# A change to a kernel

A Trainium2 kernel in raw Bass. Each change is traced through the code before it is run; then its result is given, and at the end why.

## The inputs

From the reference program:

~~~python
kernel_name = 'mk_audio_tower_d1_tok_audfeat256_r4_0cbbad'
~~~

The reference program's inputs, by name, type and shape:

~~~text
x: float32 [64, 1, 10240]
L0_tok_conv0_w: float32 [128, 1, 10]
L0_tok_conv0_b: float32 [128]
L0_tok_conv1_w: float32 [128, 128, 8]
L0_tok_conv1_b: float32 [128]
L0_tok_conv2_w: float32 [128, 128, 4]
L0_tok_conv2_b: float32 [128]
L0_tok_conv3_w: float32 [128, 128, 4]
L0_tok_conv3_b: float32 [128]
L0_tok_n0_w: float32 [128]
L0_tok_n0_b: float32 [128]
L0_tok_n1_w: float32 [128]
L0_tok_n1_b: float32 [128]
L0_tok_n2_w: float32 [128]
L0_tok_n2_b: float32 [128]
L0_tok_n3_w: float32 [128]
L0_tok_n3_b: float32 [128]
L0_tok_n4_w: float32 [128]
L0_tok_n4_b: float32 [128]
L0_tok_mlp_w1: float32 [128, 512]
L0_tok_mlp_b1: float32 [512]
L0_tok_mlp_w2: float32 [512, 512]
L0_tok_mlp_b2: float32 [512]
L0_tok_mlp_w3: float32 [512, 1]
L0_tok_mlp_b3: float32 [1]
L0_attn_wq: float32 [1024, 64]
L0_attn_wkv: float32 [128, 64]
L0_attn_wo: float32 [64, 1024]
L0_attn_q_norm_w: float32 [64]
L0_attn_k_norm_w: float32 [64]
L0_ffn_gamma: float32 [64]
L0_ffn_beta: float32 [64]
L0_ffn_Wr: float32 [64, 8]
L0_ffn_br: float32 [8]
L0_ffn_W1: float32 [8, 64, 128]
L0_ffn_b1: float32 [8, 128]
L0_ffn_W2: float32 [8, 128, 64]
L0_ffn_b2: float32 [8, 64]
~~~

## The kernel

This version passes the check below. Parts that the changes do not touch are left out, as marked.

~~~python
from contextlib import ExitStack, contextmanager
import numpy as np
import concourse.bass as bass
from concourse import mybir
F32 = mybir.dt.float32
BF16 = mybir.dt.bfloat16
F32R = mybir.dt.float32r
U32 = mybir.dt.uint32
ALU = mybir.AluOpType
ACT = mybir.ActivationFunctionType
AX_X = mybir.AxisListType.X
B = 64
L = 10240
C = 128
K0, ST0, PAD0 = 10, 5, 3
T0, T1, T2, T3 = 2048, 512, 256, 128
TN = T3 // 2
DMLP = 512
NH, DH = 16, 64
E, HID = 8, 128
# ... lines 21 to 23 left out
QUADS = B // 4
KR = K0 + 1
NG = 8
GR = NG * KR
GC = T0 // NG
# ... lines 29 to 33 left out
def offsets(table):
    at, out = 0, {}
# ... lines 36 to 39 left out
def pipeline(eng, count, stages, unroll=2):
# ... lines 41 to 61 left out
        before = names[:names.index(stage)]
        for m in range(n, -1, -1):
            for s in reversed(before):
                if bank[s] == bank[stage] and 0 <= m - lag[s] < count:
                    return s, i + (m - lag[s] - lo)
            before = names
        return None
    return prev
ORDER_CONV = [
# ... lines 71 to 85 stand in the diff
    return (lambda: eng.tensor_copy(high, x),
            lambda: eng.tensor_tensor(low, x, high.bitcast(F32), ALU.subtract))
def three_passes(pe, out, wh, wl, xh, xl, start, stop):
    pe.matmul(out, wh, xh, start=start, stop=False)
    pe.matmul(out, wh, xl, start=False, stop=False)
    return pe.matmul(out, wl, xh, start=False, stop=stop)
def audio_tower(nc, A, out):
    const_at, n_const = offsets(CONSTS)
    with ExitStack() as ctx:
        def sb(name, shape, dt=F32):
            return ctx.enter_context(nc.sbuf_tensor(name, shape, dt))
        def sem(name):
            return ctx.enter_context(nc.semaphore(name))
        ps = ctx.enter_context(nc.psum_tensor("ps", [128, 8, 512], F32))
        const = sb("const", [128, n_const])
        K = {name: const[:, a:a + n] for name, (a, n) in const_at.items()}
        par = sb("par", [128, len(PARAMS)])
        P_ = {name: par[:, n:n + 1] for n, name in enumerate(PARAMS)}
        mw1 = sb("mw1", [128, DMLP])
        mw2 = sb("mw2", [128, 4, DMLP])
        mcol = sb("mcol", [128, 13])
# ... lines 107 to 116 stand in the diff
        w0h, w0l = (sb(n, [GR, NG, C], F32R) for n in ("w0h", "w0l"))
        w123h, w123l = (sb(n, [128, 16, C], F32R) for n in ("w123h", "w123l"))
        onesr = sb("onesr", [128, 128], F32R)
        wmean = sb("wmean", [128, 16])
        w0mean = sb("w0mean", [GR, NG + 1])
        w0t = sb("w0t", [128, GR])
        gram = sb("gram", [GR, GR])
        bcen = sb("bcen", [128, 3])
        epsc = sb("epsc", [128, 2])
        carrier = sb("carrier", [128, 2])
# ... lines 127 to 133 left out
        w0 = raw.enter_context(nc.sbuf_tensor("w0", [GR, NG + 1, C], F32))
        w123 = raw.enter_context(nc.sbuf_tensor("w123", [128, 16, C], F32))
# ... lines 136 to 140 left out
        with nc.Block() as block:
            @block.sync
            def _(sp):
                sp.dma_start(const[:], A["const"]).then_inc(ld_const, 16)
                sp.dma_start(par[:], A["par"]).then_inc(ld_const, 16)
                sp.dma_start(w0[:], A["w0"]).then_inc(ld_const, 16)
# ... lines 147 to 153 left out
            def _(ve):
# ... lines 155 to 158 left out
                ve.tensor_reduce(w0mean[:], w0[:], AX_X, ALU.add).then_inc(su_v, 1)
                ve.wait_ge(su_v, 3)
                ve.tensor_scalar(w0mean[:], w0mean[:], 1.0 / C, None, ALU.mult).then_inc(su_v, 1)
                ve.wait_ge(su_v, 4)
                ve.tensor_tensor(w0[:], w0[:], w0mean[:].unsqueeze(2).to_broadcast([GR, NG + 1, C]),
                                 ALU.subtract).then_inc(su_v, 1)
                ve.tensor_copy(identb[:], K["ident"]).then_inc(su_v, 1)
                ve.tensor_copy(maskb[:], K["mask"].unsqueeze(1).to_broadcast([128, 4, 128])).then_inc(su_v, 1)
                ve.wait_ge(ld_conv, 16)
                ve.tensor_reduce(wmean[:], w123[:], AX_X, ALU.add).then_inc(su_v, 1)
                ve.wait_ge(su_v, 8)
                ve.tensor_scalar(wmean[:], wmean[:], 1.0 / C, None, ALU.mult).then_inc(su_v, 1)
                ve.wait_ge(su_v, 9)
                ve.tensor_tensor(w123[:], w123[:], wmean[:].unsqueeze(2).to_broadcast([128, 16, C]),
                                 ALU.subtract).then_inc(su_v, 1)
# ... lines 174 to 178 left out
                ve.tensor_tensor(gram[:], ps[0:GR, 2, 0:GR], K["gmask"][0:GR, 0:GR], ALU.mult).then_inc(su_v, 1)
                ve.wait_ge(ld_late, 13 * 16)
                ve.scalar_tensor_tensor(out=wqk[:], in0=qkw[:, 0:DH], scalar=float(DH) ** -0.5,
                                        in1=qkw[:, DH:2 * DH], op0=ALU.mult, op1=ALU.mult).then_inc(su_v, 1)
                high, low = split(ve, w0h[:], w0l[:], w0[:, 0:NG, :])
# ... lines 184 to 186 left out
                high, low = split(ve, w123h[:], w123l[:], w123[:])
# ... lines 188 to 190 left out
                ve.tensor_copy(onesr[:], K["ones"]).then_inc(su_v, 1)
                ve.wait_ge(su_v, 19)
            @block.tensor
            def _(pe):
                pe.wait_ge(ld_const, 48)
                pe.wait_ge(su_v, 5)
                pe.transpose(ps[:, 0, 0:GR], w0[:, NG, :], K["ident"][0:GR, 0:GR]).then_inc(su_p, 1)
                pe.matmul(ps[:, 1, 0:3], K["cmat"], par[:, 0:3], start=True, stop=True).then_inc(su_p, 1)
                pe.wait_ge(su_v, 11)
                pe.matmul(ps[0:GR, 2, 0:GR], w0t[:], w0t[:], start=True, stop=True).then_inc(su_p, 1)
        raw.close()
        V = dict(carrier=carrier, ps=ps, K=K, P=P_, w0h=w0h, w0l=w0l, w123h=w123h, w123l=w123l, onesr=onesr,
# ... lines 203 to 216 left out
                def _(po):
                    po.sem_clear(range(min(numbers), max(numbers) + 1))
        with ExitStack() as tok:
            V["h3"] = tok.enter_context(nc.sbuf_tensor("h3", [128, B * T3], F32))
# ... lines 221 to 223 left out
            V["h4"] = tok.enter_context(nc.sbuf_tensor("h4", [128, B, TN], F32))
# ... lines 225 to 228 left out
def conv_phase(nc, A, V, sem):
    ps, K, P_, epsc, bcen = V["ps"], V["K"], V["P"], V["epsc"], V["bcen"]
    w0h, w0l, w123h, w123l, onesr = (V[n] for n in ("w0h", "w0l", "w123h", "w123l", "onesr"))
    gram, h3 = V["gram"], V["h3"]
    prev = previous(ORDER_CONV, PAIRS)
    with ExitStack() as ctx:
        def sb(name, shape, dt=F32):
            return ctx.enter_context(nc.sbuf_tensor(name, shape, dt))
        x8 = sb("x8", [GR, 2, 2 * GC])
        xh, xl = (sb(n, [GR, 2, 2 * GC], F32R) for n in ("x0h", "x0l"))
# ... lines 239 to 253 left out
        filled = {s: sem("cf_" + s) for s, _, _ in ORDER_CONV}
# ... lines 255 to 258 left out
        s_xh = sem("s_xh")
        s_xl = sem("s_xl")
# ... lines 261 to 281 left out
        with nc.Block() as block:
            @block.sync
            def _(sp):
                def load(i, lo):
                    if lo >= 2:
                        sp.wait_ge(s_xs, i - 1)
                    sp.dma_start(x8[:, lo % 2, :], A["x8"][bass.ds(i * GR, GR), :]).then_inc(ld_x[lo % 2], 16)
                pipeline(sp, PAIRS, [(load, 0)])
            @block.tensor
            def _(pe):
# ... lines 292 to 307 left out
                    def f(i, lo):
                        bank_free(stage, i, lo)
                        pe.wait_ge(s_xl, i + 1)
                        for q in (2 * half, 2 * half + 1):
                            for g in range(2):
                                last = three_passes(pe, ps[:, q, g * GC:(g + 1) * GC], w0h[:, 2 * q + g, :],
                                                    w0l[:, 2 * q + g, :], xh[:, lo % 2, row * GC:(row + 1) * GC],
                                                    xl[:, lo % 2, row * GC:(row + 1) * GC], True, True)
                        last.then_inc(filled[stage], 1)
                    return f
                def conv1(row):
                    stage = "conv1" + "ab"[row]
                    def f(i, lo):
                        bank_free(stage, i, lo)
                        pe.wait_ge(s_pad0[row], i + 1)
                        for t in range(8):
                            a, q = t // 4, t % 4
                            at = q * PH0 + a
# ... lines 326 to 329 left out
                def conv23(stage, hh, hl, w_at, n_out, padded):
                    def f(i, lo):
                        bank_free(stage, i, lo)
                        pe.wait_ge(padded, i + 1)
                        for t in range(4):
                            at = (t % 2) * (n_out + 1) + t // 2
# ... lines 336 to 342 left out
                    def f(i, lo):
                        bank_free("var" + s, i, lo)
                        pe.wait_ge(s_sql[s], i + 1)
                        pe.matmul(bank["var" + s][:, 0:WIDTH[s]], onesr[:], sqh[s][:], start=True, stop=False)
                        pe.matmul(bank["var" + s][:, 0:WIDTH[s]], onesr[:], sql[s][:], start=False,
                                  stop=True).then_inc(filled["var" + s], 1)
# ... lines 349 to 360 left out
                    def f(i, lo):
                        ac.wait_ge(filled[stage], i + 1)
                        if row == 1:
                            ac.wait_ge(s_h0l[f"conv0a{half}"], i + 1)
                        elif lo >= 1:
                            ac.wait_ge(s_h0l[f"conv0b{half}"], i)
                        ac.activation(h0f[:, half, :, :], ps[:, 2 * half:2 * half + 2, :], ACT.Relu, bias=P_["e0"],
                                      scale=P_["g0"]).then_inc(s_h0[stage], 1)
                    return f
                def square(s, stage):
                    def f(i, lo):
                        ac.wait_ge(filled[stage], i + 1)
                        if lo >= 1:
                            ac.wait_ge(s_sql[s], i)
                        ac.activation(sq[s][:], YB[s], ACT.Square, bias=bcen[:, BIAS[s]:BIAS[s] + 1]
                                      ).then_inc(s_sq[s], 1)
                    return f
                def rsqrt(s):
                    def f(i, lo):
                        ac.wait_ge(filled["var" + s], i + 1)
                        if lo >= 1:
                            ac.wait_ge((s_act if s == "3" else s_hl)[s], i)
                        ac.activation(rs[s][:], bank["var" + s][:, 0:WIDTH[s]], ACT.Ln, bias=epsc[:, 0:1],
                                      scale=1.0 / (C - 1)).then_inc(s_ln[s], 1)
                        ac.wait_ge(s_ln[s], i + 1)
                        ac.activation(rs[s][:], rs[s][:], ACT.Exp, scale=-0.5).then_inc(s_rs[s], 1)
# ... lines 387 to 395 left out
                    def f(i, lo):
                        ac.wait_ge(s_yn[s], i + 1)
                        ac.activation(rs[s][:], rs[s][:], ACT.Relu, bias=P_["e" + s[0]], scale=P_["g" + s[0]]
                                      ).then_inc(s_act[s], 1)
# ... lines 400 to 415 left out
            def _(ve):
# ... lines 417 to 421 left out
                def scaled(i, lo):
# ... lines 423 to 426 left out
                    high, low = split(ve, xh[:, lo % 2, :], xl[:, lo % 2, :], xs[:])
# ... lines 428 to 434 left out
                def split0(row, half):
                    stage = "conv0" + "ab"[row] + "01"[half]
                    def f(i, lo):
# ... lines 438 to 442 left out
                        high, low = split(ve, oh, ol, h0f[:, half, :, :])
# ... lines 444 to 447 left out
                def split_sq(s):
                    def f(i, lo):
                        ve.wait_ge(s_sq[s], i + 1)
                        if lo >= 1:
                            ve.wait_ge(filled["var" + s], i)
                        high, low = split(ve, sqh[s][:], sql[s][:], sq[s][:])
                        high().then_inc(s_sqh[s], 1)
                        ve.wait_ge(s_sqh[s], i + 1)
                        low().then_inc(s_sql[s], 1)
                    return f
                def norm(s):
                    def f(i, lo):
                        ve.wait_ge(s_rs[s], i + 1)
                        ve.scalar_tensor_tensor(out=rs[s][:], in0=YB[s], scalar=bcen[:, BIAS[s]:BIAS[s] + 1],
                                                in1=rs[s][:], op0=ALU.add, op1=ALU.mult).then_inc(s_yn[s], 1)
# ... lines 463 to 494 left out
            def _(po):
# ... lines 496 to 500 left out
                def pad0(row):
                    def f(i, lo):
                        po.wait_ge(s_h0l["conv0" + "ab"[row] + "0"], i + 1)
                        po.wait_ge(s_h0l["conv0" + "ab"[row] + "1"], i + 1)
                        for h in (h0h[:, row, :], h0l[:, row, :]):
                            for to, frm in ((0, 1), (PH0, 3 * PH0), (3 * PH0 - 1, PH0 - 1),
                                            (4 * PH0 - 1, 4 * PH0 - 2)):
                                last = copy_edge(h[:, to:to + 1], h[:, frm:frm + 1])
                        last.then_inc(s_pad0[row], 1)
                    return f
                def pad1(i, lo):
                    po.wait_ge(s_hl["1a"], i + 1)
                    po.wait_ge(s_hl["1b"], i + 1)
# ... lines 514 to 517 left out
                def pad2(i, lo):
                    po.wait_ge(s_hl["2"], i + 1)
# ... lines 520 to 523 left out
                stages = {"pad0a": pad0(0), "pad0b": pad0(1), "pad1": pad1, "pad2": pad2}
                pipeline(po, PAIRS, [(stages[s], lag) for s, lag in (
                    ("pad0a", 0), ("pad0b", 0), ("pad2", 2), ("pad1", 1)
                )])
def importance_phase(nc, V, sem):
    ps, K, h3, cs = V["ps"], V["K"], V["h3"], V["cs"]
    mw1, mw2, mcol = V["mw1"], V["mw2"], V["mcol"]
    NT = 4 * T3
    prev = previous(ORDER_MLP, QUADS)
# ... lines 533 to 545 stand in the diff
        with nc.Block() as block:
            @block.tensor
            def _(pe):
                def layer1(m):
                    def f(i, lo):
# ... lines 551 to 558 stand in the diff
                        p = prev(f"m2{m}", i, lo)
# ... lines 560 to 577 stand in the diff
                pipeline(pe, QUADS, [(stages[s], lag) for s, lag, _ in ORDER_MLP])
                pe.wait_ge(s_imp, 1)
                pe.matmul(ps[:, 0, 0:B], K["ones"], imp[:], start=True, stop=True).then_inc(s_tot, 1)
                pe.wait_ge(s_imp, 3)
                pe.matmul(ps[:, 1, 0:B], K["stri"], impn[:], start=True, stop=True)
                pe.matmul(ps[:, 1, B:2 * B], K["tri"], impn[:], start=True, stop=True).then_inc(s_tot, 1)
            @block.scalar
            def _(ac):
# ... lines 586 to 601 stand in the diff
                ac.preload_act_table_set("gelu_and_others")
                pipeline(ac, QUADS, [s for m in range(4) for s in ((gelu1(m), 0), (gelu2(m), 1))])
                ac.wait_ge(filled["m3"], QUADS)
# ... lines 605 to 610 stand in the diff
                ve.reciprocal(rtot[:], ps[:, 0, 0:B]).then_inc(s_imp, 1)
                ve.wait_ge(s_imp, 2)
                ve.scalar_tensor_tensor(out=impn[:], in0=imp[:], scalar=float(TN), in1=rtot[:], op0=ALU.mult,
                                        op1=ALU.mult).then_inc(s_imp, 1)
                ve.wait_ge(s_tot, 2)
                ve.tensor_copy(cs[:], ps[:, 1, 0:2 * B].rearrange("p (k b) -> p k b", k=2)).then_inc(s_cum, 1)
                ve.wait_ge(s_cum, 1)
def pool_phase(nc, V, sem):
    ps, K, P_, epsc = V["ps"], V["K"], V["P"], V["epsc"]
    h3, cs, h4, mv, rstd = V["h3"], V["cs"], V["h4"], V["mv"], V["rstd"]
    prev = previous(ORDER_POOL, PAIRS)
    with ExitStack() as ctx:
        def sb(name, shape, dt=F32):
            return ctx.enter_context(nc.sbuf_tensor(name, shape, dt))
# ... lines 625 to 628 left out
        st = sb("pst", [128, 6])
# ... lines 630 to 632 left out
        xh = sb("xh", [128, 2, C])
# ... lines 634 to 636 left out
        filled = {s: sem("pf_" + s) for s, _, _ in ORDER_POOL}
# ... lines 638 to 640 left out
        s_xh, s_h4, s_st4, s_mv, s_all = (sem("p_" + n) for n in ("xh", "h4", "st4", "mv", "all"))
        read = {"hT": s_hT, "pool": s_xh, "poolT": s_h4}
        with nc.Block() as block:
            @block.tensor
            def _(pe):
# ... lines 646 to 664 left out
                def pool_t(i, lo):
# ... lines 666 to 668 left out
                    pe.wait_ge(s_xh, i + 1)
                    pe.transpose(ps[:, 1, 0:128], xh[:, lo % 2, :], K["ident"]).then_inc(filled["poolT"], 1)
# ... lines 671 to 755 left out
def attention_phase(nc, V, sem):
    ps, K, epsc = V["ps"], V["K"], V["epsc"]
    h4, mv, rstd = V["h4"], V["mv"], V["rstd"]
    wqkv, wo, wqk, identb, maskb = V["wqkv"], V["wo"], V["wqk"], V["identb"], V["maskb"]
    T, QK = C, NH * DH
    prev = previous(ORDER_ATT, B)
    HH = NH // 2
    with ExitStack() as ctx:
        def sb(name, shape, dt=F32):
            return ctx.enter_context(nc.sbuf_tensor(name, shape, dt))
# ... lines 766 to 789 left out
        st = sb("ast", [T, 6])
        mvs = sb("amvs", [T, 2])
        lrs = sb("alrs", [T, B])
        filled = {s: sem("af_" + s) for s, _, _ in ORDER_ATT}
# ... lines 794 to 796 left out
        S = {n: sem("a_" + n) for n in names + tuple(quarters)}
# ... lines 798 to 802 left out
        with nc.Block() as block:
            @block.tensor
            def _(pe):
# ... lines 806 to 815 left out
                    def f(i, lo):
                        bank_free(stage, i, lo)
                        if lo == 0:
                            pe.wait_ge(S["zero"], 3)
                        pe.wait_ge(S["xT"], i + 1)
                        pe.matmul(bank[stage][:, 0:n], xT[:, lo % 2, :], wh[:, at:at + n], start=True, stop=False)
                        pe.matmul(bank[stage][:, 0:n], xT[:, lo % 2, :], wl[:, at:at + n], start=False,
                                  stop=True).then_inc(filled[stage], 1)
                    return f
                def q_t(h):
                    def f(i, lo):
                        bank_free(f"qt{h}", i, lo)
                        pe.wait_ge(S[f"qr{h}"], i + 1)
                        for p in range(4):
                            at = (4 * h + p) * 2 * DH
                            last = pe.transpose(bank[f"qt{h}"][:, p * T:(p + 1) * T], qr[:, at:at + 2 * DH], K["ident"])
                        last.then_inc(filled[f"qt{h}"], 1)
# ... lines 833 to 853 left out
                    def f(i, lo):
                        bank_free(f"pt{q}", i, lo)
                        pe.wait_ge(S[f"pn{q}"], i + 1)
                        for n in range(4):
                            last = pe.transpose(bank[f"pt{q}"][:, n * T:(n + 1) * T], pb[:, lo % 2, 4 * q + n, :],
                                                K["ident"])
                        last.then_inc(filled[f"pt{q}"], 1)
# ... lines 861 to 886 left out
            def _(ve):
                def layer_norm(i, lo):
# ... lines 889 to 895 left out
                    high, low = split(ve, xn[:, lo % 2, 0:DH], xn[:, lo % 2, DH:2 * DH], xf[:])
# ... lines 897 to 905 left out
                    ve.tensor_copy(xT[:, lo % 2, :], bank["xt"][:, 0:T]).then_inc(S["xT"], 1)
# ... lines 907 to 964 left out
                    def f(i, lo):
                        ve.wait_ge(S[f"ex{q}"], i + 1)
                        if lo >= 2:
                            ve.wait_ge(S[f"pn{q}"], i - 1)
                        ve.reciprocal(rc[:, lo % 2, 4 * q:4 * q + 4], sm[:, lo % 2, 4 * q:4 * q + 4]
                                      ).then_inc(S[f"rc{q}"], 1)
                    return f
                def p_copy(q):
                    def f(i, lo):
                        ve.wait_ge(filled[f"pt{q}"], i + 1)
                        if lo >= 1:
                            ve.wait_ge(filled[f"pv{q // 2}"], i)
                        ve.tensor_copy(pT[:, 4 * q:4 * q + 4, :], bank[f"pt{q}"].rearrange("p (h t) -> p h t", h=4)
                                       ).then_inc(S[f"pT{q}"], 1)
# ... lines 979 to 994 left out
                high, low = split(ve, wh[:], wl[:], wqkv[:])
# ... lines 996 to 1013 left out
            def _(ac):
# ... lines 1015 to 1050 left out
                    def f(i, lo):
                        ac.wait_ge(filled[f"qt{h}"], i + 1)
                        if lo >= 2:
                            ac.wait_ge(filled[f"sc{2 * h}"], i - 1)
                            ac.wait_ge(filled[f"sc{2 * h + 1}"], i - 1)
                        ac.activation(qT[:, lo % 2, 4 * h:4 * h + 4, :],
                                      bank[f"qt{h}"].rearrange("p (h t) -> p h t", h=4), ACT.Copy
                                      ).then_inc(S[f"qT{h}"], 1)
                    return f
                def o_copy(h):
                    def f(i, lo):
                        ac.wait_ge(filled[f"pv{h}"], i + 1)
                        if lo >= 1:
                            ac.wait_ge(filled["wo"], i)
                        ac.activation(oT[:, 4 * h:4 * h + 4, :], bank[f"pv{h}"].rearrange("p (h t) -> p h t", h=4),
                                      ACT.Copy).then_inc(S[f"oT{h}"], 1)
# ... lines 1067 to 1073 left out
                ac.wait_ge(S["mv"], B)
                ac.activation(lrs[:], mv[:, :, 1], ACT.Ln, bias=epsc[:, 0:1]).then_inc(S["all"], 1)
# ... lines 1076 to 1079 left out
            def _(po):
                def rotate(part, at, n, products):
                    def f(i, lo):
                        po.wait_ge(S[products], i + 1)
                        if lo >= 1:
                            if part == "k":
                                po.wait_ge(S["kn"], i)
                            else:
                                po.wait_ge(filled[f"qt{part}"], i)
                            po.wait_ge(S["sqa" if part == "0" else "sqb"], i)
# ... lines 1090 to 1092 left out
                def normalize(q):
                    def f(i, lo):
                        po.wait_ge(S[f"rc{q}"], i + 1)
                        p = pb[:, lo % 2, 4 * q:4 * q + 4, :]
                        po.tensor_tensor(p, p, rc[:, lo % 2, 4 * q:4 * q + 4].unsqueeze(2).to_broadcast([T, 4, T]),
                                         ALU.mult).then_inc(S[f"pn{q}"], 1)
                    return f
                def v_pass(i, lo):
                    po.wait_ge(S["v"], i + 1)
                    if lo >= 2:
                        po.wait_ge(filled["pv0"], i - 1)
                        po.wait_ge(filled["pv1"], i - 1)
                    po.tensor_tensor(vs[:, lo % 2, :], vt[:, lo % 2, :], K["ones"][:, 0:DH], ALU.mult
# ... lines 1106 to 1109 left out
                pipeline(po, B, [(stages[s], lag) for s, lag in (
                    ("add1", 2), ("addk", 2), ("pn3", 4), ("pn2", 4), ("pn1", 3), ("add0", 1), ("vp", 3), ("pn0", 3)
                )])
def ffn_phase(nc, V, out, sem):
    ps, K, epsc = V["ps"], V["K"], V["epsc"]
    h4, mv, rstd = V["h4"], V["mv"], V["rstd"]
    fcol, fwr, fbr, fw1, fb1, fw2, fb2 = (V[n] for n in ("fcol", "fwr", "fbr", "fw1", "fb1", "fw2", "fb2"))
    T, NT = C, 4 * C
# ... lines 1118 to 1132 stand in the diff
        idf = sb("fidf", [T, 4, 2])
        df = sb("fdf", [T, 4])
        ex = sb("fex", [T, 4])
        ex1 = sb("fex1", [T, 4])
# ... lines 1137 to 1143 stand in the diff
        with nc.Block() as block:
            @block.tensor
            def _(pe):
                def x_t(i, lo):
                    p = prev("xt", i, lo)
                    if p:
# ... lines 1150 to 1156 stand in the diff
                    if p:
# ... lines 1158 to 1164 stand in the diff
            @block.scalar
            def _(ac):
                ac.preload_act_table_set("natural_log_exp_and_others")
                def rsqrt(i, lo):
                    ac.wait_ge(S["m3"], i + 1)
                    ac.activation(l3[:], m3[:, lo % 2, :, 1], ACT.Ln, bias=epsc[:, 0:1]).then_inc(S["l3"], 1)
                    ac.wait_ge(S["l3"], i + 1)
                    if lo >= 2:
                        ac.wait_ge(S["x2"], i - 1)
                    ac.activation(r3[:, lo % 2, :], l3[:], ACT.Exp, scale=-0.5).then_inc(S["r3"], 1)
                def affine(i, lo):
                    ac.wait_ge(filled["xt"], i + 1)
# ... lines 1177 to 1183 stand in the diff
                    if lo >= 1:
# ... lines 1185 to 1196 stand in the diff
                    if lo >= 2:
                        ve.wait_ge(S["x2"], i - 1)
                    for r in range(4):
                        last = ve.tensor_scalar(xs1[:, lo % 2, r, :],
                                                h4[:, bass.ds(4 * i + r, 1), :].rearrange("p a n -> p (a n)"),
                                                mv[:, bass.ds(4 * i + r, 1), 0:1].rearrange("p a n -> p (a n)"),
                                                rstd[:, bass.ds(4 * i + r, 1)], ALU.subtract, ALU.mult)
                    last.then_inc(S["x1"], 1)
                    ve.wait_ge(S["x1"], i + 1)
                    if lo >= 1:
                        ve.wait_ge(S["m3"], i)
                    for r in range(4):
                        last = ve.bn_stats(st[:, r, :], xs1[:, lo % 2, r, :])
                    last.then_inc(S["st"], 1)
                    ve.wait_ge(S["st"], i + 1)
                    if lo >= 2:
                        ve.wait_ge(S["r3"], i - 1)
                    stand_alone(ve, V)
                    for r in range(4):
                        last = ve.bn_aggr(m3[:, lo % 2, r, :], st[:, r, :])
                    last.then_inc(S["m3"], 1)
                def second_norm(i, lo):
                    ve.wait_ge(S["r3"], i + 1)
# ... lines 1220 to 1226 stand in the diff
                    ve.wait_ge(filled["lg"], i + 1)
                    if lo >= 1:
                        ve.wait_ge(S["idx"], 2 * i)
                    ve.tensor_tensor(lg[:], ps[:, 1, 0:4 * E].rearrange("p (r e) -> p r e", r=4),
                                     fbr[:].unsqueeze(1).to_broadcast([T, 4, E]), ALU.add).then_inc(S["lg"], 1)
                    ve.wait_ge(S["lg"], i + 1)
                    stand_alone(ve, V)
                    for r in range(4):
                        last = ve.max(top[:, r, :], lg[:, r, :])
                    last.then_inc(S["top"], 1)
                    ve.wait_ge(S["top"], i + 1)
                    if lo >= 1:
                        ve.wait_ge(S["ex"], i)
                    ve.tensor_tensor(df[:], top[:, :, 1], top[:, :, 0], ALU.subtract).then_inc(S["df"], 1)
                    for r in range(4):
                        last = ve.max_index(idx[:, r, :], top[:, r, :], lg[:, r, :])
                    last.then_inc(S["idx"], 1)
                    ve.wait_ge(S["idx"], 2 * i + 1)
                    ve.tensor_copy(idf[:], idx[:, :, 0:2]).then_inc(S["idx"], 1)
                def spread(i, lo):
                    ve.wait_ge(S["ex"], i + 1)
                    ve.wait_ge(S["idx"], 2 * i + 2)
                    if lo >= 1:
                        ve.wait_ge(S["wf"], 2 * i)
                    ve.tensor_scalar(ex1[:], ex[:], 1.0, None, ALU.add).then_inc(S["w"], 1)
# ... lines 1252 to 1254 left out
                    ve.tensor_tensor(w12[:, 1, :], w12[:, 0, :], ex[:], ALU.mult).then_inc(S["w"], 1)
                    ve.wait_ge(S["w"], 3 * i + 3)
                    for k in range(2):
                        last = ve.tensor_tensor(hot[:, k, :, :], K["iota8"].unsqueeze(1).to_broadcast([T, 4, E]),
                                                idf[:, :, k:k + 1].to_broadcast([T, 4, E]), ALU.is_equal)
                    last.then_inc(S["wf"], 1)
                    ve.wait_ge(S["wf"], 2 * i + 1)
                    ve.tensor_tensor(hot[:], hot[:], w12[:].unsqueeze(3).to_broadcast([T, 2, 4, E]), ALU.mult
                                     ).then_inc(S["done"], 1)
# ... lines 1264 to 1274 stand in the diff
        yo = sb("fyo", [T, 2, 2, DH])
        filled = {s: sem("ef_" + s) for s, _, _ in ORDER_EXP}
# ... lines 1277 to 1289 stand in the diff
                    def f(i, lo):
                        pe.wait_ge(s_h[e], i + 1)
                        if e == 0 and lo >= 2:
# ... lines 1293 to 1299 stand in the diff
                stages = {**{f"w1{e}": up(e) for e in range(E)}, **{f"w2{e}": down(e) for e in range(E)}}
                pipeline(pe, PAIRS, [(stages[s], lag) for s, lag, _ in ORDER_EXP])
            @block.scalar
            def _(ac):
# ... lines 1304 to 1314 stand in the diff
                pipeline(ac, PAIRS, [(gelu(e), 0) for e in range(E)])
            @block.vector
            def _(ve):
                def bias(i, lo):
                    ve.wait_ge(filled["w27"], i + 1)
                    if lo >= 2:
                        ve.wait_ge(X["yw"], i - 1)
                    ve.tensor_tensor(yb[:, lo % 2, :, :], ps[:, 2 + 2 * (lo % 2):4 + 2 * (lo % 2), :],
                                     fb2[:].unsqueeze(1).to_broadcast([T, 2, E * DH]), ALU.add).then_inc(X["yb"], 1)
# ... lines 1324 to 1336 left out
            def _(po):
                def weigh(i, lo):
                    po.wait_ge(X["yb"], i + 1)
                    if lo >= 2:
                        po.wait_ge(X["ys"], i - 1)
# ... lines 1342 to 1349 left out
            def _(sp):
                def store(i, lo):
                    sp.wait_ge(X["yo"], i + 1)
                    sp.dma_start(out_v[:, bass.ds(2 * i, 2), :], yo[:, lo % 2, :, :]).then_inc(stored[lo % 2], 16)
                pipeline(sp, PAIRS, [(store, 0)])
                for s in stored:
                    sp.wait_ge(s, 16 * (PAIRS // 2))
# ... lines 1357 to 1370 left out
    return np.concatenate([np.asarray(cols[n], np.float32) for n, _ in CONSTS], 1)
# ... lines 1372 to 1378 left out
def kernel(**inputs):
# ... lines 1380 to 1386 left out
    w0 = np.zeros((NG, KR, NG + 1, C), np.float32)
# ... lines 1388 to 1393 left out
    mcol = np.concatenate([a["tok_mlp_b1"].reshape(4, 128).T, a["tok_mlp_b2"].reshape(4, 128).T,
                           a["tok_mlp_w3"].reshape(4, 128).T,
                           np.broadcast_to(a["tok_mlp_b3"].reshape(1, 1), (128, 1))], 1)
    halves = np.concatenate([np.arange(0, DH, 2), np.arange(1, DH, 2)])
    wq = a["attn_wq"].reshape(NH, DH, DH)[:, halves].reshape(NH * DH, DH)
    wkv = a["attn_wkv"]
    arrays = {
        "x8": x8.reshape(PAIRS * GR, 2 * GC),
        "const": shape_constants(),
        "par": par,
        "w0": w0.reshape(GR, NG + 1, C),
        "w123": np.concatenate(taps, 1),
        "mw1": a["tok_mlp_w1"],
        "mw2": a["tok_mlp_w2"].reshape(4, 128, DMLP).transpose(1, 0, 2),
        "mcol": mcol,
# ... lines 1409 to 1418 stand in the diff
    }
    nc = _bacc.Bacc("TRN2", target_bir_lowering=False, num_devices=1)
    A = {}
    for name in list(arrays):
        v = np.ascontiguousarray(arrays.pop(name))
        arrays[f"in_{name}"] = v
        A[name] = nc.dram_tensor(f"in_{name}", v.shape, F32, kind="ExternalInput").ap()
    out = nc.dram_tensor("out", (B, C, TN), F32, kind="ExternalOutput").ap()
# ... lines 1427 to 1429 left out
~~~

## The check

Each version is built for the chip and then run in the instruction-level simulator with its race detector on. The run must end, and the outputs must be finite and agree with the reference within bounds. A version can fail by a data race, a semaphore race, a deadlock, NaN or inf, wrong values, a read of memory that it has not written, or a refusal by the build. The simulator fills memory that was never written with NaN and refuses most reads of bytes that still belong to an earlier tile.

## Change 1, to the kernel above

~~~diff
--- before.py
+++ after.py
@@ -71,15 +71,14 @@
     ("conv1a", 2, "ya"), ("statu", 0, "aux"), ("var3", 5, "var"), ("conv0a1", 1, "y0b"), ("statv", 0, "var"),
     ("conv1b", 2, "yb"), ("conv0b0", 1, "y0a"), ("var1a", 2, "var"), ("conv0b1", 1, "y0b"),
     ("var1b", 2, "var"), ("conv2", 3, "aux"), ("conv3", 4, "yb"), ("conv0a0", 0, "y0a"), ("var2", 3, "var")]
-ORDER_MLP = [("m10", 0, "z0"), ("m20", 1, "w0"), ("m11", 0, "z1"), ("m21", 1, "w1"), ("m12", 0, "z0"),
-             ("m22", 1, "w2"), ("m13", 0, "z1"), ("m23", 1, "w3"), ("m3", 2, "imp")]
+ORDER_MLP = [("m10", 1, "z0"), ("m20", 2, "w0"), ("m11", 1, "z1"), ("m21", 2, "w1"), ("m12", 1, "z0"),
+             ("m22", 2, "w2"), ("m13", 1, "z1"), ("m23", 2, "w3"), ("m3", 3, "imp")]
 ORDER_POOL = [("hT", 0, "h"), ("pool", 1, "p"), ("poolT", 2, "t")]
 ORDER_ATT = [("q0", 1, "m1"), ("pt3", 4, "p1"), ("pt2", 4, "p0"), ("kt", 2, "m1"), ("kv", 1, "m0"), ("qt0", 1, "m1"),
              ("pv0", 4, "m0"), ("sc0", 2, "s0"), ("xt", 0, "m1"), ("q1", 1, "m0"), ("sc1", 2, "s1"), ("sc2", 2, "s2"),
              ("sc3", 2, "s3"), ("pv1", 4, "m0"), ("qt1", 1, "m1"), ("pt0", 3, "p0"), ("pt1", 3, "p1"), ("wo", 4, "m0")]
 ORDER_ROUTE = [("xt", 1, "a"), ("lg", 2, "b")]
-ORDER_EXP = [("w10", 0, "h0"), ("w27", 1, "y")] + [
-    s for e in range(1, E) for s in ((f"w1{e}", 0, f"h{e % 2}"), (f"w2{e - 1}", 0, "y"))]
+ORDER_EXP = [s for e in range(E) for s in ((f"w1{e}", 0, f"h{e % 4}"), (f"w2{(e - 3) % E}", int(e < 3), "y"))]
 def stand_alone(ve, V):
     ve.tensor_copy(V["carrier"][:, 1:2], V["carrier"][:, 0:1])
 def split(eng, high, low, x):
@@ -107,10 +106,10 @@
         wqkv = sb("wqkv", [2 * DH, NH * DH + 2 * DH])
         wo = sb("wo", [128, NH // 2, DH])
         qkw = sb("qkw", [128, 2 * DH])
-        fcol = sb("fcol", [64, 2])
+        fcol = sb("fcol", [2 * DH, 2])
         fwr = sb("fwr", [DH, E])
         fbr = sb("fbr", [128, E])
-        fw1 = sb("fw1", [DH, E, HID])
+        fw1 = sb("fw1", [2 * DH, E, HID])
         fb1 = sb("fb1", [HID, E])
         fw2 = sb("fw2", [HID, E, DH])
         fb2 = sb("fb2", [128, E * DH])
@@ -533,13 +532,22 @@
     with ExitStack() as ctx:
         def sb(name, shape, dt=F32):
             return ctx.enter_context(nc.sbuf_tensor(name, shape, dt))
-        z1 = sb("z1", [128, 2, 4, NT])
+        w1h, w1l = (sb(n, [128, DMLP], F32R) for n in ("mw1h", "mw1l"))
+        w2h, w2l = (sb(n, [128, 4, DMLP], F32R) for n in ("mw2h", "mw2l"))
+        xh, xl = (sb(n, [128, 2, NT], F32R) for n in ("mxh", "mxl"))
+        z1f = sb("z1f", [128, 4, NT])
+        z1h, z1l = (sb(n, [128, 2, 4, NT], F32R) for n in ("z1h", "z1l"))
         z2 = sb("z2", [128, 2, 4, NT])
+        acc = sb("acc", [128, 4, NT])
         imp = sb("imp", [128, B])
         impn = sb("impn", [128, B])
         rtot = sb("rtot", [128, B])
         filled = {s: sem("mf_" + s) for s, _, _ in ORDER_MLP}
         s_z1 = [sem(f"s_z1{m}") for m in range(4)]
+        s_w, s_xh, s_xl = sem("s_w"), sem("m_xh"), sem("m_xl")
+        s_zh = [sem(f"s_zh{m}") for m in range(4)]
+        s_zl = [sem(f"s_zl{m}") for m in range(4)]
+        s_acc = [sem(f"s_acc{m}") for m in range(4)]
         s_z2 = [sem(f"s_z2{m}") for m in range(4)]
         s_sig, s_imp, s_tot, s_cum = sem("s_sig"), sem("s_imp"), sem("s_tot"), sem("s_cum")
         read = {**{f"m1{m}": s_z1[m] for m in range(4)}, **{f"m2{m}": s_z2[m] for m in range(4)}}
@@ -551,8 +559,10 @@
                         p = prev(f"m1{m}", i, lo)
                         if p:
                             pe.wait_ge(read[p[0]], p[1] + 1)
-                        pe.matmul(ps[:, m % 2, :], mw1[:, m * 128:(m + 1) * 128], h3[:, bass.ds(i * NT, NT)],
-                                  start=True, stop=True).then_inc(filled[f"m1{m}"], 1)
+                        pe.wait_ge(s_xl, i + 1)
+                        at = slice(m * 128, (m + 1) * 128)
+                        three_passes(pe, ps[:, m % 2, :], w1h[:, at], w1l[:, at], xh[:, lo % 2, :], xl[:, lo % 2, :],
+                                     True, True).then_inc(filled[f"m1{m}"], 1)
                     return f
                 def layer2(m):
                     def f(i, lo):
@@ -560,18 +570,18 @@
                         if p:
                             pe.wait_ge(read[p[0]], p[1] + 1)
                         if m == 0:
-                            pe.wait_ge(s_z1[3], i + 1)
+                            pe.wait_ge(s_zl[3], i + 1)
+                        at = slice(m * 128, (m + 1) * 128)
                         for k in range(4):
-                            last = pe.matmul(ps[:, 2 + m, :], mw2[:, k, m * 128:(m + 1) * 128], z1[:, lo % 2, k, :],
-                                             start=(k == 0), stop=(k == 3))
+                            last = three_passes(pe, ps[:, 2 + m, :], w2h[:, k, at], w2l[:, k, at],
+                                                z1h[:, lo % 2, k, :], z1l[:, lo % 2, k, :], k == 0, k == 3)
                         last.then_inc(filled[f"m2{m}"], 1)
                     return f
                 def layer3(i, lo):
-                    pe.wait_ge(s_z2[3], i + 1)
+                    pe.wait_ge(s_acc[3], i + 1)
                     for r in range(4):
-                        for k in range(4):
-                            last = pe.matmul(ps[:, 6, bass.ds(4 * i + r, 1)], z2[:, lo % 2, k, r * T3:(r + 1) * T3],
-                                             mcol[:, 8 + k:9 + k], start=(k == 0), stop=(k == 3))
+                        last = pe.matmul(ps[:, 6, bass.ds(4 * i + r, 1)], acc[:, 3, r * T3:(r + 1) * T3],
+                                         K["ones"][:, 0:1], start=True, stop=True)
                     last.then_inc(filled["m3"], 1)
                 stages = {**{f"m1{m}": layer1(m) for m in range(4)}, **{f"m2{m}": layer2(m) for m in range(4)},
                           "m3": layer3}
@@ -586,16 +596,16 @@
                 def gelu1(m):
                     def f(i, lo):
                         ac.wait_ge(filled[f"m1{m}"], i + 1)
-                        if lo >= 2:
-                            ac.wait_ge(filled["m23"], i - 1)
-                        ac.activation(z1[:, lo % 2, m, :], ps[:, m % 2, :], ACT.Gelu,
+                        if lo >= 1:
+                            ac.wait_ge(s_zl[m], i)
+                        ac.activation(z1f[:, m, :], ps[:, m % 2, :], ACT.Gelu,
                                       bias=mcol[:, m:m + 1]).then_inc(s_z1[m], 1)
                     return f
                 def gelu2(m):
                     def f(i, lo):
                         ac.wait_ge(filled[f"m2{m}"], i + 1)
                         if lo >= 2:
-                            ac.wait_ge(filled["m3"], i - 1)
+                            ac.wait_ge(s_acc[m], i - 1)
                         ac.activation(z2[:, lo % 2, m, :], ps[:, 2 + m, :], ACT.Gelu,
                                       bias=mcol[:, 4 + m:5 + m]).then_inc(s_z2[m], 1)
                     return f
@@ -605,6 +615,50 @@
                 ac.activation(imp[:], ps[:, 6, 0:B], ACT.Sigmoid, bias=mcol[:, 12:13]).then_inc(s_sig, 1)
             @block.vector
             def _(ve):
+                for n, (h, l, w) in enumerate(((w1h, w1l, mw1), (w2h, w2l, mw2))):
+                    high, low = split(ve, h[:], l[:], w[:])
+                    high().then_inc(s_w, 1)
+                    ve.wait_ge(s_w, 2 * n + 1)
+                    low().then_inc(s_w, 1)
+                ve.wait_ge(s_w, 4)
+                def split_x(i, lo):
+                    if lo >= 2:
+                        ve.wait_ge(filled["m13"], i - 1)
+                    x = h3[:, bass.ds(i * NT, NT)]
+                    high, low = split(ve, xh[:, lo % 2, :], xl[:, lo % 2, :], x)
+                    high().then_inc(s_xh, 1)
+                    stand_alone(ve, V)
+                    ve.wait_ge(s_xh, i + 1)
+                    low().then_inc(s_xl, 1)
+                def split_z(m):
+                    def f(i, lo):
+                        ve.wait_ge(s_z1[m], i + 1)
+                        if lo >= 2:
+                            ve.wait_ge(filled["m23"], i - 1)
+                        high, low = split(ve, z1h[:, lo % 2, m, :], z1l[:, lo % 2, m, :], z1f[:, m, :])
+                        high().then_inc(s_zh[m], 1)
+                        ve.wait_ge(s_zh[m], i + 1)
+                        low().then_inc(s_zl[m], 1)
+                    return f
+                def weigh(m):
+                    def f(i, lo):
+                        ve.wait_ge(s_z2[m], i + 1)
+                        w = mcol[:, 8 + m:9 + m]
+                        if m == 3:
+                            if lo >= 1:
+                                ve.wait_ge(filled["m3"], i)
+                        elif lo >= 1:
+                            ve.wait_ge(s_acc[m + 1], i)
+                        if m == 0:
+                            ve.tensor_scalar(acc[:, 0, :], z2[:, lo % 2, 0, :], w, None, ALU.mult
+                                             ).then_inc(s_acc[0], 1)
+                        else:
+                            ve.wait_ge(s_acc[m - 1], i + 1)
+                            ve.scalar_tensor_tensor(out=acc[:, m, :], in0=z2[:, lo % 2, m, :], scalar=w,
+                                                    in1=acc[:, m - 1, :], op0=ALU.mult, op1=ALU.add
+                                                    ).then_inc(s_acc[m], 1)
+                    return f
+                pipeline(ve, QUADS, [(split_x, 0)] + [s for m in range(4) for s in ((split_z(m), 1), (weigh(m), 2))])
                 ve.wait_ge(s_sig, 1)
                 ve.tensor_scalar(imp[:], imp[:], EPS, None, ALU.add).then_inc(s_imp, 1)
                 ve.wait_ge(s_tot, 1)
@@ -1118,15 +1172,17 @@
     with ExitStack() as ctx:
         def sb(name, shape, dt=F32):
             return ctx.enter_context(nc.sbuf_tensor(name, shape, dt))
-        xa = sb("xa", [DH, B * T])
+        xa = sb("xa", [2 * DH, B * T], F32R)
+        w1h, w1l = (sb(n, [2 * DH, E, HID], F32R) for n in ("fw1h", "fw1l"))
+        xr = sb("fxr", [2 * DH, NT], F32R)
         wf = sb("wf", [T, B, E])
         xs1 = sb("xs1", [T, 2, 4, DH])
         st = sb("fst", [T, 4, 6])
         m3 = sb("fm3", [T, 2, 4, 2])
         l3 = sb("fl3", [T, 4])
         r3 = sb("fr3", [T, 2, 4])
-        xs2 = sb("xs2", [T, 2, 4, 128])
-        xt = sb("fxt", [DH, 2, NT])
+        xs2 = sb("xs2", [T, 2, 4, 2, DH])
+        xt = sb("fxt", [2 * DH, 2, NT])
         lg = sb("flg", [T, 4, E])
         top = sb("ftop", [T, 4, 8])
         idx = sb("fidx", [T, 4, 8], U32)
@@ -1137,7 +1193,7 @@
         w12 = sb("fw12", [T, 2, 4])
         hot = sb("fhot", [T, 2, 4, E])
         filled = {s: sem("rf_" + s) for s, _, _ in ORDER_ROUTE}
-        names = ("x1", "st", "m3", "l3", "r3", "x2", "xt", "xa", "lg", "top", "idx", "df", "ex", "w", "wf", "done", "zero")
+        names = ("x1", "st", "m3", "l3", "r3", "x2", "xt", "xa", "lg", "top", "idx", "df", "ex", "w", "wf", "done", "zero", "xr")
         S = {n: sem("r_" + n) for n in names}
         prev = previous(ORDER_ROUTE, QUADS)
         read = {"xt": S["xt"], "lg": S["lg"]}
@@ -1150,7 +1206,7 @@
                         pe.wait_ge(read[p[0]], p[1] + 1)
                     pe.wait_ge(S["x2"], i + 1)
                     for r in range(4):
-                        last = pe.transpose(ps[:, 0, r * T:(r + 1) * T], xs2[:, lo % 2, r, :], K["ident"])
+                        last = pe.transpose(ps[:, 0, r * T:(r + 1) * T], xs2[:, lo % 2, r, :, :].rearrange("p a d -> p (a d)"), K["ident"])
                     last.then_inc(filled["xt"], 1)
                 def route(i, lo):
                     p = prev("lg", i, lo)
@@ -1158,7 +1214,7 @@
                         pe.wait_ge(read[p[0]], p[1] + 1)
                     pe.wait_ge(S["xt"], i + 1)
                     for r in range(4):
-                        last = pe.matmul(ps[:, 1, r * E:(r + 1) * E], xt[:, lo % 2, r * T:(r + 1) * T], fwr[:],
+                        last = pe.matmul(ps[:, 1, r * E:(r + 1) * E], xt[0:DH, lo % 2, r * T:(r + 1) * T], fwr[:],
                                          start=True, stop=True)
                     last.then_inc(filled["lg"], 1)
                 pipeline(pe, QUADS, [(x_t, 1), (route, 2)])
@@ -1177,7 +1233,7 @@
                     if lo >= 2:
                         ac.wait_ge(filled["lg"], i - 1)
                         ac.wait_ge(S["xa"], i - 1)
-                    ac.activation(xt[:, lo % 2, :], ps[0:DH, 0, :], ACT.Identity, bias=fcol[:, 1:2],
+                    ac.activation(xt[:, lo % 2, :], ps[:, 0, :], ACT.Identity, bias=fcol[:, 1:2],
                                   scale=fcol[:, 0:1]).then_inc(S["xt"], 1)
                 def expd(i, lo):
                     ac.wait_ge(S["df"], i + 1)
@@ -1185,12 +1241,6 @@
                         ac.wait_ge(S["w"], 3 * i)
                     ac.activation(ex[:], df[:], ACT.Exp).then_inc(S["ex"], 1)
                 pipeline(ac, QUADS, [(rsqrt, 0), (affine, 1), (expd, 2)])
-            @block.gpsimd
-            def _(po):
-                def keep(i, lo):
-                    po.wait_ge(S["xt"], i + 1)
-                    po.tensor_copy(xa[:, bass.ds(i * NT, NT)], xt[:, lo % 2, :]).then_inc(S["xa"], 1)
-                pipeline(po, QUADS, [(keep, 1)])
             @block.vector
             def _(ve):
                 def first_norm(i, lo):
@@ -1220,7 +1270,9 @@
                     if lo >= 2:
                         ve.wait_ge(filled["xt"], i - 1)
                     for r in range(4):
-                        last = ve.tensor_scalar(xs2[:, lo % 2, r, 0:DH], xs1[:, lo % 2, r, :], m3[:, lo % 2, r, 0:1],
+                        last = ve.tensor_scalar(xs2[:, lo % 2, r, :, :],
+                                                xs1[:, lo % 2, r, :].unsqueeze(1).to_broadcast([T, 2, DH]),
+                                                m3[:, lo % 2, r, 0:1],
                                                 r3[:, lo % 2, r:r + 1], ALU.subtract, ALU.mult)
                     last.then_inc(S["x2"], 1)
                 def best_two(i, lo):
@@ -1264,11 +1316,26 @@
                     ve.wait_ge(S["done"], i + 1)
                     ve.tensor_tensor(wf[:, bass.ds(4 * i, 4), :], hot[:, 0, :, :], hot[:, 1, :, :], ALU.add
                                      ).then_inc(S["wf"], 1)
-                ve.memset(xs2[:], 0.0).then_inc(S["zero"], 1)
+                def keep(i, lo):
+                    ve.wait_ge(S["xt"], i + 1)
+                    if lo >= 1:
+                        ve.wait_ge(S["xa"], i)
+                    ve.tensor_copy(xr[:], xt[:, lo % 2, :]).then_inc(S["xr"], 1)
+                    ve.wait_ge(S["xr"], i + 1)
+                    at = bass.ds(i * NT, NT)
+                    stand_alone(ve, V)
+                    ve.tensor_copy(xa[0:DH, at], xr[0:DH, :].bitcast(F32))
+                    ve.tensor_tensor(xa[DH:2 * DH, at], xt[DH:2 * DH, lo % 2, :], xr[DH:2 * DH, :].bitcast(F32),
+                                     ALU.subtract).then_inc(S["xa"], 1)
+                high, low = split(ve, w1h[:], w1l[:], fw1[:])
+                high().then_inc(S["zero"], 1)
                 ve.wait_ge(S["zero"], 1)
-                pipeline(ve, QUADS, [(first_norm, 0), (second_norm, 0), (best_two, 2), (spread, 2)])
+                low().then_inc(S["zero"], 1)
+                ve.wait_ge(S["zero"], 2)
+                pipeline(ve, QUADS, [(first_norm, 0), (second_norm, 0), (keep, 1), (best_two, 2), (spread, 2)])
+                ve.wait_ge(S["xa"], QUADS)
                 ve.wait_ge(S["wf"], 2 * QUADS)
-        hh = sb("fhh", [HID, 2, 2 * T])
+        hh = sb("fhh", [HID, 4, 2 * T])
         yb = sb("fyb", [T, 2, 2, E * DH])
         yw = sb("fyw", [T, 2, 2, E * DH])
         ys = sb("fys", [T, 2, DH])
@@ -1277,13 +1344,16 @@
         X = {n: sem("e_" + n) for n in ("yb", "yw", "ys", "yo")}
         s_h = [sem(f"e_h{e}") for e in range(E)]
         stored = [sem("stored0"), sem("stored1")]
+        HB = (0, 1, 6, 7)
         out_v = out.rearrange("b t d -> t b d")
         with nc.Block() as block:
             @block.tensor
             def _(pe):
                 def up(e):
                     def f(i, lo):
-                        pe.matmul(ps[:, e % 2, 0:2 * T], fw1[:, e, :], xa[:, bass.ds(i * 2 * T, 2 * T)], start=True,
+                        x = xa[:, bass.ds(i * 2 * T, 2 * T)]
+                        pe.matmul(ps[:, HB[e % 4], 0:2 * T], w1h[:, e, :], x, start=True, stop=False)
+                        pe.matmul(ps[:, HB[e % 4], 0:2 * T], w1l[:, e, :], x, start=False,
                                   stop=True).then_inc(filled[f"w1{e}"], 1)
                     return f
                 def down(e):
@@ -1293,7 +1363,7 @@
                             pe.wait_ge(X["yb"], i - 1)
                         for r in range(2):
                             last = pe.matmul(ps[:, 2 + 2 * (lo % 2) + r, e * DH:(e + 1) * DH],
-                                             hh[:, e % 2, r * T:(r + 1) * T], fw2[:, e, :], start=True, stop=True,
+                                             hh[:, e % 4, r * T:(r + 1) * T], fw2[:, e, :], start=True, stop=True,
                                              skip_group_check=True)
                         last.then_inc(filled[f"w2{e}"], 1)
                     return f
@@ -1304,11 +1374,11 @@
                 def gelu(e):
                     def f(i, lo):
                         ac.wait_ge(filled[f"w1{e}"], i + 1)
-                        if e >= 2:
-                            ac.wait_ge(filled[f"w2{e - 2}"], i + 1)
+                        if e >= 4:
+                            ac.wait_ge(filled[f"w2{e - 4}"], i + 1)
                         elif lo >= 1:
-                            ac.wait_ge(filled[f"w2{e + E - 2}"], i)
-                        ac.activation(hh[:, e % 2, :], ps[:, e % 2, 0:2 * T], ACT.Gelu,
+                            ac.wait_ge(filled[f"w2{e + E - 4}"], i)
+                        ac.activation(hh[:, e % 4, :], ps[:, HB[e % 4], 0:2 * T], ACT.Gelu,
                                       bias=fb1[:, e:e + 1]).then_inc(s_h[e], 1)
                     return f
                 ac.preload_act_table_set("gelu_and_others")
@@ -1409,10 +1479,10 @@
         "wqkv": np.concatenate([np.concatenate([wq.T, wkv[0:DH][halves].T, wkv[DH:].T], 1)] * 2, 0),
         "wo": a["attn_wo"].T.reshape(NH // 2, 2 * DH, DH).transpose(1, 0, 2),
         "qkw": np.broadcast_to(np.concatenate([a["attn_q_norm_w"][halves], a["attn_k_norm_w"][halves]]), (128, 2 * DH)),
-        "fcol": np.stack([a["ffn_gamma"], a["ffn_beta"]], 1),
+        "fcol": np.tile(np.stack([a["ffn_gamma"], a["ffn_beta"]], 1), (2, 1)),
         "fwr": a["ffn_Wr"],
         "fbr": np.broadcast_to(a["ffn_br"], (128, E)),
-        "fw1": a["ffn_W1"].transpose(1, 0, 2),
+        "fw1": np.tile(a["ffn_W1"].transpose(1, 0, 2), (2, 1, 1)),
         "fb1": a["ffn_b1"].T,
         "fw2": a["ffn_W2"].transpose(1, 0, 2),
         "fb2": np.broadcast_to(a["ffn_b2"].reshape(E * DH), (128, E * DH)),
~~~

### Trace

1. The hunks, in order.
- Orders: ORDER_MLP lags become 1/2/3. ORDER_EXP uses four h slots, and w25..w27 get lag 1.
- `fcol` and `fw1` grow to 128 partitions.
- Importance buffers: F32R pairs `w1h/l`, `w2h/l`, `xh/l`, `z1h/l`, plus `z1f` and `acc`, and semaphores s_w, s_xh, s_xl, s_zh, s_zl, s_acc.
- Layers 1 and 2 use `three_passes`; layer 3 multiplies `acc[:, 3]` by ones.
- gelu1 writes `z1f`; gelu2 waits on s_acc.
- Vector gains weight splits, split_x, split_z and weigh.
- Routing buffers: `xa` is F32R over 128 partitions; `w1h/l` and `xr` are new; `xs2` and `xt` are reshaped; semaphore "xr" is added.
- Transpose, route and affine are adapted; the gpsimd `keep` goes; second_norm writes two copies; the zero memset goes; vector `keep` arrives.
- Experts: `hh` has 4 slots, HB = (0, 1, 6, 7), two matmuls per up, new gelu waits.
- Host: `fcol` and `fw1` are tiled twice.

2. MLP weight splits. Who orders `w1h`/`w2l` before the first matmul? Vector does high (s_w 1), waits 1, low (2), then 3, 4, and `ve.wait_ge(s_w, 4)`. split_x(0) follows, and layer 1 waits `pe.wait_ge(s_xl, i + 1)`. The weights therefore precede s_xl = 1. Operands are [128, 512] and [128, 4, 512] on both sides of the copy. Closed.

3. `xh/xl`, two slots. split_x(2) rewrites slot 0 after `filled["m13"]` >= 1, so m13(0) has finished. MATMULs start and complete in program order, as the Trainium skill states for the TensorE queue, so m10..m12(0) are finished too. The low half waits s_xh >= i + 1. The last trip, i = 15, waits m13 >= 14. Parity: PE indexes `lo % 2` at lag 1, and the routing x_t also ran at lag 1 with `lo % 2`. Closed.

4. `z1f` and `z1h/l`. gelu1(m) for i = 1 waits s_zl[m] >= 1, and both split instructions have read `z1f[:, m]` by then, since the increment sits on low and high was waited through s_zh. split_z at i = 2 waits m23 >= 1, the last layer-2 reader of i = 0. Layer 2 waits only `s_zl[3]` at m == 0. Are zl[0..2] covered? VE issues split_z0..3 in order on a strict FIFO, and each high was waited. A later split's low follows the earlier ones, and VE's wait on s_zh[3] >= i + 1 lies after low of m = 2. Closed.

5. `acc` and `z2`. weigh(0), i = 1, overwrites acc 0 after s_acc[1] >= 1, which is the only reader. weigh(1) and weigh(2) wait on s_acc[2] and s_acc[3]; weigh(3) waits m3 >= 1, the PE reader. Reads of acc[m-1] wait s_acc[m-1] >= i + 1. gelu2 at i = 2 waits s_acc[m] >= 1, and layer 3 no longer reads `z2`. The result is sum over m of w3·z2, then a ones reduction over partitions, equal to the old four-k sum. Each m3 column is one start/stop matmul in bank 6, so the cleared written-bits harm no open group. Closed.

6. Could the new lags deadlock? At tick n PE does m10(n-1), m20(n-2), ..., m23(n-2), m3(n-3). VE does split_x(n), split_z0(n-1), weigh0(n-2), ..., split_z3(n-1), weigh3(n-2). Middle tick n = 6: split_x(6) needs m13(4), PE tick 5. That tick also needs m20(3), hence zl3(3), which is VE tick 4. VE split_z0(5) needs gelu1(0)(5), hence m10(5) in PE tick 6 and zl0(4) from VE tick 5. m10(5) follows m3(2) of PE tick 5, which needs acc3(2) from VE tick 4. weigh0(4) needs m20(4), in PE tick 6, with zl3(4) from VE tick 5. m12(5) needs gelu1(0)(5). weigh3(4) needs m3 >= 4, meaning m3(3), the last item of PE tick 6; before it stands m23(4), which weigh3(4) needs anyway through z2; m3(3) needs acc3(3), VE tick 5. ACT runs gelu1(m)(t), gelu2(m)(t-1); its gelu2(m)(4) waits s_acc[m] >= 3, meaning weigh(m)(2), long done. Every edge points backwards. The tail has only fewer stages. No cycle.

7. MLP PSUM. m1 alternates banks 0 and 1 with `prev` waits on s_z1, m2 uses 2 to 5 with s_z2, both still in `read`. Layer-2 groups open with `k == 0` and close with `k == 3`, one group per bank. Closed.

8. Space. Importance adds 4 + 16 + 8 KiB for split weights and x, then z1f 8, z1h/l 32 against the old z1 of 16, and acc 8: about 60 KiB net. Visible neighbours are h3 32, z2 16, w0h/l 8, w123h/l 16, mw1/mw2 10 and some 15 KiB of small weights. The printed part is near 160 KiB against roughly 208; `const` is left out, so the full total cannot be formed. No evidence of overflow.

9. second_norm and transpose. The memset is gone: is any byte of `xs2` unwritten? Output `[T, 2, DH]` from a step-0 read fills all 128 columns, and x_t waits "x2". `filled["xt"]` >= i - 1 guards reuse. The transpose output fills 128 partitions of bank 0, and affine reads all 128 with a 128-row `fcol`, tiled on the host. The load of `fcol` itself is left out; both printed shapes agree. Route slices `xt[0:DH]`, matching `fwr`. Closed.

10. Vector `keep`. xr(1) is written after "xa" >= 1, past both readers, because the increment is on the second and the queue is FIFO. "xr" >= i + 1 precedes the reads. affine(2) overwrites xt slot 0 after xa >= 1 and lg >= 1. The first copy to `xa[0:DH]` has no increment; is it seen by the experts? The subtract behind it increments "xa", VE waits "xa" >= 16 and the block then ends. The Trainium skill's warning on same-engine read-after-write does not bite: the subtract reads `xr` and `xt`, never that copy's output. The subtract's inputs both start at partition 64, so the two-quadrant hang condition is absent.

11. Order with keep: VE tick n holds first/second_norm(n), keep(n-1), best_two(n-2), spread(n-2). keep(5) needs affine(5), PE x_t(5) and x2(5), which is VE tick 5; affine(5) wants xa >= 4, keep(3), and lg >= 4, route(3) of PE tick 5. ACT's expd(3) sits in tick 5, before affine(5), and needs best_two(3) of VE tick 5. No cycle. Removing gpsimd's `keep` leaves no wait without its producer. "zero" reaches 2 from the two splits and is waited at 1 and 2.

12. Expert mathematics: stacked `fw1` against [x high; x low] gives W·x; w1h then w1l in one group gives the full product. Low parts land in F32R, as `split` does. Contraction is 128 on both operands. Closed.

13. Expert banks. `up` has no bank wait, so order must supply it. The sequence is w10, w25', w11, w26', w12, w27', w13, w20, w14, w21, w15, w22, w16, w23, w17, w24 (prime: previous pair). w14 reuses bank 0 after w20, which waited s_h[0]. w10 of the next pair follows w24, which waited s_h[4]; w11 follows w25', w12 follows w26', w13 follows w27'. All reuse follows the gelu read. Y banks 2 to 5 do not meet HB. w20(i) waits yb >= i - 1, and w25(i-1) writes the other parity's banks while bias(i-1) still awaits w27.

14. `hh`: gelu(4) waits w20 >= i + 1, gelu(0) of the next trip w24 >= i, gelu(3) w27 >= i. PE reaches w20 without needing gelu(4). In gelu(1..3) the waited w25..w27' stand before w11..w13 or directly before them. The drain tick runs w25..w27 of the last pair. Closed.

15. Weighing: no fault was found. The riskiest new access is `up` writing HB banks with no wait of its own, closed by `pe.wait_ge(s_h[e], i + 1)` in the earlier `down`. Remaining doubt lies in unprinted load lines and in the space total. The forecast is a pass.

Verdict before the run: it passes the check (chance of passing: 83 in 100).

### Result

The version failed with a data race.

~~~text
RaceCondition: Single-core race (core 0)
WRITE(carrier) without proper synchronization with prior op WRITE(carrier) which is DVE instruction #1178, but this WRITE is only synchronized with DVE instructions through #1177.
Prior Instruction I-3470 : DVE TensorCopy out=[dt.float32@carrier_set+1:[[2, 128], [1, 1]]] in=[dt.float32@carrier_set:[[2, 128], [1, 1]]] 
Current Instruction I-3474 : DVE TensorCopy out=[dt.float32@carrier_set+1:[[2, 128], [1, 1]]] in=[dt.float32@carrier_set:[[2, 128], [1, 1]]] 
~~~

## Why change 1 failed

Another version passed the same check. Against the failing version:

~~~diff
--- before.py
+++ after.py
@@ -627,8 +627,8 @@
                     x = h3[:, bass.ds(i * NT, NT)]
                     high, low = split(ve, xh[:, lo % 2, :], xl[:, lo % 2, :], x)
                     high().then_inc(s_xh, 1)
+                    ve.wait_ge(s_xh, i + 1)
                     stand_alone(ve, V)
-                    ve.wait_ge(s_xh, i + 1)
                     low().then_inc(s_xl, 1)
                 def split_z(m):
                     def f(i, lo):
@@ -1322,8 +1322,8 @@
                         ve.wait_ge(S["xa"], i)
                     ve.tensor_copy(xr[:], xt[:, lo % 2, :]).then_inc(S["xr"], 1)
                     ve.wait_ge(S["xr"], i + 1)
+                    stand_alone(ve, V)
                     at = bass.ds(i * NT, NT)
-                    stand_alone(ve, V)
                     ve.tensor_copy(xa[0:DH, at], xr[0:DH, :].bitcast(F32))
                     ve.tensor_tensor(xa[DH:2 * DH, at], xt[DH:2 * DH, lo % 2, :], xr[DH:2 * DH, :].bitcast(F32),
                                      ALU.subtract).then_inc(S["xa"], 1)
~~~

The message reports two writes of the same `carrier` cell, both from `ve.tensor_copy(V["carrier"][:, 1:2], V["carrier"][:, 0:1])`. That copy increments no semaphore, so a wait on a later Vector instruction's increment, or an explicit drain, has to order it.

The failing `split_x` runs `high().then_inc(s_xh, 1)`, `stand_alone(ve, V)`, `ve.wait_ge(s_xh, i + 1)`, `low()`. The pair is likely trips 0 and 1, because at lag 0 nothing stands between them. Carrier I-3470, then wait, low and next high, then carrier I-3474 fits the five ids. The wait reaches `s_xh` 1, which high of trip 0 gave. High is just before the carrier copy, so it covers #1177 and not #1178.

The rule comes from the message: Vector's own queue order is not counted, and a wait covers instructions through the one that incremented.

The first hunk's move puts the second wait, `s_xh` 2, before carrier 1. High of trip 1 was issued after carrier 0, so carrier 0 is covered. That is a real ordering edge. The other printed hunk only moves `at`; the wait already stood before `stand_alone` there.

On a chip (not run) both copies put column 0 into column 1, no printed line reads column 1, and the skill page makes the Vector queue strict FIFO. Only the checker objects.

The trace in hindsight. No step visited `stand_alone(ve, V)`. Step 3 covered `split_x` with "The low half waits s_xh >= i + 1" and closed on `xh/xl` alone; step 10 likewise passed over the `carrier` copy in `keep`. Step 1 did not list `carrier` among the touched buffers. In effect, a helper without an increment was treated as touching nothing that needs ordering.

The printed helper body shows a write to one fixed cell, and `split_x` repeats it every trip. The printed order, copy before `ve.wait_ge(s_xh, i + 1)`, shows that the wait counts the instruction ahead of the copy.

The older uses differ. In `best_two` the call follows `ve.wait_ge(S["lg"], i + 1)`, and in `first_norm` it follows `ve.wait_ge(S["st"], i + 1)`; both increments come from Vector instructions issued just before. In `keep` it follows the wait on "xr". Recounting the other steps' trips and banks gave no further error. Step 8's total is short: it adds the net 60 KiB, which subtracts the old `z1` of 16 KiB although that buffer is not among the listed neighbours. The new importance buffers take 76 KiB, so the listed parts come to about 173 KiB, not 160, which is still under 208.

To carry over. When a change adds a call to a helper that writes a shared scratch cell on the Vector engine without an increment, list every pair of successive calls and check that a wait on the increment of a compute instruction that the same engine issued after the earlier write, directly or through another engine that waited for it, or an explicit drain, stands before the later one, even though both writes are on one engine.
